# A change to a kernel

A Trainium2 kernel in Tile for eight cores. Each change is traced through the code before it is run; then its result is given, and at the end why.

## The inputs

From the reference program:

~~~python
kernel_name = 'mk_xattn_seq_d1_seqx_r4_5ea32c'
_drawn_inputs = setup_float32
def setup_float32(seed: int=0):
    np.random.seed(seed)
    _w = jnp.asarray
    def _rec_inputs():
        import jax
        import jax.numpy as jnp
        _rk = jax.random.key(0)
        x = -0.000125 + 0.9999 * jax.random.normal(jax.random.fold_in(_rk, 1), (32, 128, 1024), jnp.float32)
        _lenS = 128 - jax.random.randint(jax.random.fold_in(_rk, 7), (32,), 0, max(1, 128 // 4) + 1, jnp.int32)
        _lenS2 = 128 - jax.random.randint(jax.random.fold_in(_rk, 8), (32,), 0, max(1, 128 // 4) + 1, jnp.int32)
        _ctx_4096P = jax.random.normal(jax.random.fold_in(_rk, 11), (32, 16, 1024), jnp.float32)
        _ctx_4096c = jax.random.dirichlet(jax.random.fold_in(_rk, 511), 0.3 * jnp.ones((16,), jnp.float32), (32, 128))
        _ctx_4096t = jnp.einsum('bsk,bkd->bsd', _ctx_4096c, _ctx_4096P)
        _ctx_4096t = _ctx_4096t * jax.lax.rsqrt(jnp.mean(jnp.square(_ctx_4096t)) + 1e-12) * 0.953939
        ctx_4096 = -1.52775e-05 + 0.999936 * (_ctx_4096t + 0.3 * jax.random.normal(jax.random.fold_in(_rk, 611), (32, 128, 1024), jnp.float32))
        return (x, ctx_4096)
    x, ctx_4096 = _rec_inputs()
    def _L0_xattn_setup():
        import jax, jax.numpy as jnp
        import numpy as np
        NUM_HEADS = 8
        EPS = 1e-05
        def _conv1x1(W, b, t):
            return jnp.einsum('oc,bcl->bol', W, t) + b[None, :, None]
        key = jax.random.key(0)
        ks = jax.random.split(key, 12)
        B, C, E, L = (16, 128, 128, 1024)
        s = lambda k, shape, sc=1.0: jax.random.normal(k, shape, dtype=jnp.float32) * sc
        return {'x': s(ks[0], (B, E, L)), 'y': s(ks[1], (B, C, L)), 'Wq': s(ks[2], (E, C), 0.02), 'bq': jnp.zeros((E,), jnp.float32), 'Wk': s(ks[3], (E, C), 0.02), 'bk': jnp.zeros((E,), jnp.float32), 'Wv': s(ks[4], (E, E), 0.02), 'bv': jnp.zeros((E,), jnp.float32), 'Wo': s(ks[5], (E, E), 0.02), 'bo': jnp.zeros((E,), jnp.float32), 'gn_w': jnp.ones((E,), jnp.float32), 'gn_b': jnp.zeros((E,), jnp.float32)}
    _L0_xattn_all = _L0_xattn_setup()
    _L0_xattn_in = {k: v for k, v in _L0_xattn_all.items() if k in ('Wq', 'bq', 'Wk', 'bk', 'Wv', 'bv', 'Wo', 'bo', 'gn_w', 'gn_b')}
    del _L0_xattn_all
    return {'x': x, 'ctx_4096': ctx_4096, 'L0_xattn_Wq': _L0_xattn_in['Wq'], 'L0_xattn_bq': _L0_xattn_in['bq'], 'L0_xattn_Wk': _L0_xattn_in['Wk'], 'L0_xattn_bk': _L0_xattn_in['bk'], 'L0_xattn_Wv': _L0_xattn_in['Wv'], 'L0_xattn_bv': _L0_xattn_in['bv'], 'L0_xattn_Wo': _L0_xattn_in['Wo'], 'L0_xattn_bo': _L0_xattn_in['bo'], 'L0_xattn_gn_w': _L0_xattn_in['gn_w'], 'L0_xattn_gn_b': _L0_xattn_in['gn_b']}
def setup_float32(seed=0):
    import zlib
    import numpy as np
    out = dict(_drawn_inputs(seed))
    spreads = {'L0_xattn_bq': (0.0, 0.575),
     'L0_xattn_bk': (0.0, 0.575),
     'L0_xattn_bv': (0.0, 0.678),
     'L0_xattn_bo': (0.0, 0.1),
     'L0_xattn_gn_w': (1.0, 0.2),
     'L0_xattn_gn_b': (0.0, 0.1)}
    factors = {'ctx_4096': 4.089, 'L0_xattn_Wq': 2.903, 'L0_xattn_Wk': 2.724}
    for name, (base, spread) in spreads.items():
        noise = np.random.default_rng([zlib.crc32(name.encode()), seed]).standard_normal(out[name].shape)
        drawn = base * np.exp(spread * noise) if base else spread * noise
        out[name] = jnp.asarray(drawn.astype(out[name].dtype))
    for name, factor in factors.items():
        out[name] = (out[name] * factor).astype(out[name].dtype)
    return out
def setup_inputs():
    return {k: jnp.asarray(v).astype(jnp.bfloat16) for k, v in setup_float32(0).items()}
~~~

## The kernel

This version passes the check below.

~~~python
import concourse.bass as bass
import concourse.tile as tile
from concourse import mybir
from concourse.libnrt import PhysicalAddress
from concourse.replica_groups import logical_to_physical_core_id, get_dma_mask_from_physical
ALL = ("core_a", "core_b", "hbm")
FP = mybir.dt.float32
BF = mybir.dt.bfloat16
ALU = mybir.AluOpType
ACTF = mybir.ActivationFunctionType
NB = 4
L = 1024
E = 128
EPS = 1e-5
ORDER = (1, 4, 2, 5, 3, 6, 7)
def input_shard_spec():
    return {"x": (ALL, None, None), "ctx_4096": (ALL, None, None)}
def kernel(tc, ins, outs):
    nc = tc.nc
    x, y = ins["x"], ins["ctx_4096"]
    w = {k: ins["L0_xattn_" + k][:] for k in ("Wq", "bq", "Wk", "bk", "Wv", "bv", "Wo", "bo", "gn_w", "gn_b")}
    out = outs[0]
    PE, DVE, ACT, POOL = nc.tensor, nc.vector, nc.scalar, nc.gpsimd
    with (
        tc.sbuf_pool(name="const", bufs=1) as cp,
        tc.sbuf_pool(name="data", bufs=1) as dp,
        tc.sbuf_pool(name="work", bufs=2) as wp,
        tc.psum_pool(name="ps", bufs=1) as pp,
    ):
        land = {(r, j): dp.tile([E, L], BF, name=f"land{r}_{j}") for r in range(1, 8) for j in range(NB)}
        ob = [dp.tile([E, L], BF, name=f"ob{j}") for j in range(NB)]
        xs = [dp.tile([E, L], BF, name=f"x{j}") for j in range(NB)]
        ys = [[dp.tile([E, 512], BF, name=f"y{j}_{h}") for h in range(2)] for j in range(NB)]
        wqk = cp.tile([E, 2, E], BF, name="wqk")
        wv = cp.tile([E, E], BF, name="wv")
        wo = cp.tile([E, E], BF, name="wo")
        nc.sync.dma_start(out=wqk[:, 0, :], in_=w["Wq"])
        nc.scalar.dma_start(out=wqk[:, 1, :], in_=w["Wk"])
        nc.sync.dma_start(out=ys[0][0][:], in_=y[0][:, 0:512])
        nc.sync.dma_start(out=ys[0][1][:], in_=y[0][:, 512:1024])
        brow = cp.tile([E, 2, 2, E], BF, name="brow")
        bbc = cp.tile([E, 2, 2, E], BF, name="bbc")
        POOL.memset(brow[:], 0.0)
        ident = cp.tile([E, E], BF, name="ident")
        POOL.memset(ident[:], 1.0)
        POOL.affine_select(
            out=ident[:], in_=ident[:], pattern=[[-1, E]], compare_op=ALU.is_equal, fill=0.0, base=0, channel_multiplier=1
        )
        for i, k in enumerate(("bq", "bk")):
            for t in range(2):
                nc.gpsimd.dma_start(out=brow[0:1, t, i, :], in_=w[k][None, :])
        nc.scalar.dma_start(out=wo[:], in_=w["Wo"])
        nc.scalar.dma_start(out=wv[:], in_=w["Wv"])
        nc.sync.dma_start(out=xs[0][:], in_=x[0])
        cols = cp.tile([E, 4], BF, name="cols")
        for i, k in enumerate(("bv", "bo", "gn_w", "gn_b")):
            nc.gpsimd.dma_start(out=cols[:, i : i + 1], in_=w[k][:, None])
        ACT.preload_act_table_set("natural_log_exp_and_others")
        for j in range(1, NB):
            for h in range(2):
                nc.sync.dma_start(out=ys[j][h][:], in_=y[j][:, h * 512 : (h + 1) * 512])
            nc.sync.dma_start(out=xs[j][:], in_=x[j])
        pid = nc.sync.partition_id()
        mask = cp.tile([E, 8, 16], FP, name="mask")
        POOL.memset(mask[:], 0.0)
        POOL.affine_select(
            out=mask[:], in_=mask[:], pattern=[[-16, 8], [0, 16]], compare_op=ALU.is_ge, fill=-1e30, base=0, channel_multiplier=1
        )
        POOL.affine_select(
            out=mask[:], in_=mask[:], pattern=[[16, 8], [0, 16]], compare_op=ALU.is_ge, fill=-1e30, base=15, channel_multiplier=-1
        )
        row1 = cp.tile([E, E], BF, name="row1")
        DVE.memset(row1[:], 0.0)
        DVE.memset(row1[0:1, :], 1.0)
        avg = cp.tile([E, E], FP, name="avg")
        DVE.memset(avg[:], 1.0 / (E * L))
        eps = cp.tile([E, 1], FP, name="eps")
        DVE.memset(eps[:], EPS)
        xT = [cp.tile([E, 8, 130], BF, name=f"xT{i}") for i in range(2)]
        for t in xT:
            DVE.memset(t[:, :, 128:130], 1.0)
        wqkT = cp.tile([E, 2, E], BF, name="wqkT")
        woT = cp.tile([E, E], BF, name="woT")
        tp = pp.tile([E, 2, E], BF, tag="xt", name="tp")
        for i in range(2):
            PE.transpose(tp[:, i, :], wqk[:, i, :], ident[:])
        DVE.tensor_copy(wqkT[:], tp[:])
        tb = pp.tile([E, 2, 2, E], FP, tag="qk", bufs=2, name="tb")
        PE.matmul(tb[:], row1[:], brow[:], start=True, stop=True)
        DVE.tensor_copy(bbc[:], tb[:])
        tp2 = pp.tile([E, E], BF, tag="xt", name="tp2")
        PE.transpose(tp2[:], wo[:], ident[:])
        ACT.copy(woT[:], tp2[:])
        groups = [list(range(8))]
        with tc.collective(
            replica_groups=groups, shared_outs=[t[:] for t in land.values()], sems=7 * NB
        ) as cc:
            sem = {rj: cc.sems[i] for i, rj in enumerate(land)}
            for j in range(NB):
                qk = []
                for c in range(4):
                    ps = pp.tile([E, 2, 2, E], FP, tag="qk", bufs=2, name="qkp")
                    sb = wp.tile([E, 2, 2, E], BF, tag=f"qk{c}", name="qks")
                    on_act = c % 2 == 1
                    if on_act:
                        PE.matmul(ps[:], row1[:], brow[:], start=True, stop=False)
                    for t in range(2):
                        l0 = (c % 2) * 256 + t * 128
                        PE.matmul(
                            ps[:, t], ys[j][c // 2][:, l0 : l0 + 128], wqkT[:], start=not on_act, stop=(not on_act) or t == 1,
                        )
                    if on_act:
                        ACT.copy(sb[:], ps[:])
                    else:
                        DVE.tensor_tensor(sb[:], ps[:], bbc[:], ALU.add)
                    qk.append(sb)
                sp = pp.tile([E, E], FP, tag="sm", bufs=2, name="sp")
                for t in range(8):
                    s = qk[t // 2]
                    PE.matmul(sp[:], s[:, t % 2, 0, :], s[:, t % 2, 1, :], start=t == 0, stop=t == 7)
                op = pp.tile([E, 2, 512], FP, tag="op", name="op")
                for h in range(2):
                    PE.matmul(op[:, h, :], ident[:], xs[j][:, h * 512 : (h + 1) * 512], start=True, stop=False, skip_group_check=True)
                xp = pp.tile([E, 8, E], BF, tag="xt", name="xp")
                for t in range(8):
                    PE.transpose(xp[:, t, :], xs[j][:, t * 128 : (t + 1) * 128], ident[:])
                xt = xT[j % 2]
                ACT.copy(xt[:, 0:4, 0:128], xp[:, 0:4, :])
                DVE.tensor_copy(xt[:, 4:8, 0:128], xp[:, 4:8, :])
                gp = pp.tile([E, 130], FP, tag="xt", name="gp")
                for t in range(8):
                    PE.matmul(gp[:], xt[:, t, 0:128], xt[:, t, :], start=t == 0, stop=t == 7)
                gx = wp.tile([E, 130], BF, name="gx")
                ACT.copy(gx[:], gp[:])
                ms = wp.tile([E, E], FP, name="ms")
                nmax = wp.tile([E, 1], FP, name="nmax")
                DVE.tensor_tensor_reduce(
                    ms[:], sp[:], mask[:].rearrange("p a b -> p (a b)"), -1.0 / float(E) ** 0.5, 3e38, ALU.add, ALU.min, nmax[:]
                )
                ex = wp.tile([E, E], BF, name="ex")
                den = wp.tile([E, 1], FP, name="den")
                ACT.activation(ex[:], ms[:], ACTF.Exp, bias=nmax[:], scale=-1.0, accum_out=den[:])
                rden = wp.tile([E, 1], FP, name="rden")
                DVE.reciprocal(rden[:], den[:])
                won = wp.tile([E, E], BF, name="won")
                DVE.tensor_scalar(won[:], woT[:], rden[:], None, ALU.mult)
                p1 = pp.tile([E, E], FP, tag="sm", bufs=2, name="p1")
                PE.matmul(p1[:], ex[:], won[:], start=True, stop=True)
                p1s = wp.tile([E, E], BF, name="p1s")
                ACT.copy(p1s[:], p1[:])
                mp = pp.tile([E, E], FP, tag="sm", bufs=2, name="mp")
                PE.matmul(mp[:], wv[:], p1s[:], start=True, stop=True)
                mt = wp.tile([E, E], BF, name="mt")
                ACT.copy(mt[:], mp[:])
                mti = wp.tile([E, E], FP, name="mti")
                DVE.tensor_tensor(mti[:], mp[:], ident[:], ALU.add)
                vp = pp.tile([E, E], FP, tag="sm", bufs=2, name="vp")
                PE.matmul(vp[:], gx[:, 0:128], ident[:], start=True, stop=False)
                PE.matmul(vp[:], gx[:, 0:128], mt[:], start=False, stop=True)
                cs = pp.tile([E, 2], FP, tag="st", name="cs")
                PE.matmul(cs[:, 0:1], p1s[:], cols[:, 0:1], start=True, stop=True)
                PE.matmul(cs[:, 1:2], ident[:], gx[:, 128:129], start=True, stop=False)
                PE.matmul(cs[:, 1:2], mt[:], gx[:, 128:129], start=False, stop=True)
                for h in range(2):
                    PE.matmul(op[:, h, :], mt[:], xs[j][:, h * 512 : (h + 1) * 512], start=False, stop=True, skip_group_check=True)
                cv = wp.tile([E, 1], FP, name="cv")
                DVE.tensor_tensor(cv[:], cs[:, 0:1], cols[:, 1:2], ALU.add)
                st = wp.tile([E, 2], FP, name="st")
                DVE.scalar_tensor_tensor(st[:, 0:1], cv[:], float(L), cs[:, 1:2], ALU.mult, ALU.add)
                t1 = wp.tile([E, 1], FP, name="t1")
                DVE.tensor_tensor(t1[:], st[:, 0:1], cs[:, 1:2], ALU.add)
                t2 = wp.tile([E, 1], FP, name="t2")
                DVE.tensor_tensor(t2[:], t1[:], cv[:], ALU.mult)
                vm = wp.tile([E, E], FP, name="vm")
                DVE.tensor_tensor_reduce(vm[:], vp[:], mti[:], 1.0, t2[:], ALU.mult, ALU.add, st[:, 1:2])
                tot = pp.tile([E, 2], FP, tag="st", name="tot")
                PE.matmul(tot[:], avg[:], st[:], start=True, stop=True)
                ts = wp.tile([E, 2], FP, name="ts")
                DVE.tensor_copy(ts[:], tot[:])
                nv = wp.tile([E, 1], FP, name="nv")
                DVE.scalar_tensor_tensor(nv[:], ts[:, 0:1], ts[:, 0:1], ts[:, 1:2], ALU.mult, ALU.subtract)
                ln = wp.tile([E, 1], FP, name="ln")
                ACT.activation(ln[:], nv[:], ACTF.Ln, bias=eps[:], scale=-1.0)
                rstd = wp.tile([E, 1], FP, name="rstd")
                ACT.activation(rstd[:], ln[:], ACTF.Exp, scale=-0.5)
                cm = wp.tile([E, 1], FP, name="cm")
                DVE.tensor_tensor(cm[:], cv[:], ts[:, 0:1], ALU.subtract)
                sc = wp.tile([E, 1], FP, name="sc")
                DVE.tensor_tensor(sc[:], rstd[:], cols[:, 2:3], ALU.mult)
                bi = wp.tile([E, 1], FP, name="bi")
                DVE.scalar_tensor_tensor(bi[:], cm[:], sc[:], cols[:, 3:4], ALU.mult, ALU.add)
                ACT.activation(ob[j][:, 0:512], op[:, 0, :], ACTF.Identity, bias=bi[:], scale=sc[:])
                DVE.tensor_scalar(ob[j][:, 512:1024], op[:, 1, :], sc[:], bi[:], ALU.mult, ALU.add)
                for arm in tc.SwitchCoreId([mybir.EngineType.Pool]):
                    rank = arm.logical % 8
                    root = logical_to_physical_core_id(arm.logical - rank, arm.node_id_4)
                    pa = PhysicalAddress.from_phys(root, node_id=arm.node_id_4)
                    if rank == 0:
                        if j == 0:
                            cc.wait_entry_barrier(synchronizes=[t[:] for t in land.values()])
                        for r in range(1, 8):
                            src = logical_to_physical_core_id(arm.logical + r, arm.node_id_4)
                            n = get_dma_mask_from_physical(src, root).bit_count()
                            cc.wait_inc(sem[r, j], n, acquire=[land[r, j][:]])
                    else:
                        cc.remote_dma(
                            land[rank, j][:],
                            ob[j][:],
                            remote_sem=sem[rank, j],
                            pid=pa.pnc,
                            routing_id=pa.rid,
                            dma_engine_mask=get_dma_mask_from_physical(int(arm) % 128, root),
                        )
        with tc.If(pid == 0):
            for j in range(NB):
                nc.sync.dma_start(out=out[j], in_=ob[j][:])
                for r in ORDER:
                    nc.sync.dma_start(out=out[r * NB + j], in_=land[r, j][:])
~~~

## The check

Each version is built for the chip and then run in the instruction-level simulator with its race detector on. The run must end, and the outputs must be finite and agree with the reference within bounds. A version can fail by a data race, a semaphore race, a deadlock, NaN or inf, wrong values, a read of memory that it has not written, or a refusal by the build. The simulator fills memory that was never written with NaN and refuses most reads of bytes that still belong to an earlier tile. Tile gives a tile its slot at its first write; tiles of one tag take their slots in the order in which the code first writes them, while other ready work may be reordered; a deadlock over slots is found when the kernel is built.

## Change 1, to the kernel above

~~~diff
--- before.py
+++ after.py
@@ -1,3 +1,5 @@
+import ml_dtypes
+import numpy as np
 import concourse.bass as bass
 import concourse.tile as tile
 from concourse import mybir
@@ -8,6 +10,7 @@
 BF = mybir.dt.bfloat16
 ALU = mybir.AluOpType
 ACTF = mybir.ActivationFunctionType
+ENG = mybir.EngineType
 NB = 4
 L = 1024
 E = 128
@@ -20,7 +23,10 @@
     x, y = ins["x"], ins["ctx_4096"]
     w = {k: ins["L0_xattn_" + k][:] for k in ("Wq", "bq", "Wk", "bk", "Wv", "bv", "Wo", "bo", "gn_w", "gn_b")}
     out = outs[0]
-    PE, DVE, ACT, POOL = nc.tensor, nc.vector, nc.scalar, nc.gpsimd
+    PE, DVE, ACT = nc.tensor, nc.vector, nc.scalar
+    head = np.arange(E) // 16
+    table = np.concatenate([np.eye(E), np.where(head[:, None] == head[None, :], 0.0, -1e30)], axis=1)
+    table = nc.inline_tensor(table.astype(ml_dtypes.bfloat16), name="ident_mask")
     with (
         tc.sbuf_pool(name="const", bufs=1) as cp,
         tc.sbuf_pool(name="data", bufs=1) as dp,
@@ -31,167 +37,173 @@
         ob = [dp.tile([E, L], BF, name=f"ob{j}") for j in range(NB)]
         xs = [dp.tile([E, L], BF, name=f"x{j}") for j in range(NB)]
         ys = [[dp.tile([E, 512], BF, name=f"y{j}_{h}") for h in range(2)] for j in range(NB)]
+        def load_y(eng, j, h):
+            eng.dma_start(out=ys[j][h][:], in_=y[j][:, h * 512 : (h + 1) * 512])
+        im = cp.tile([E, 2 * E], BF, name="im")
+        ident, mask = im[:, 0:E], im[:, E : 2 * E]
         wqk = cp.tile([E, 2, E], BF, name="wqk")
         wv = cp.tile([E, E], BF, name="wv")
         wo = cp.tile([E, E], BF, name="wo")
+        bbc = cp.tile([E, 2, E], BF, name="bbc")
+        cols = cp.tile([E, 4], BF, name="cols")
+        nc.scalar.dma_start(out=im[:], in_=table[:])
         nc.sync.dma_start(out=wqk[:, 0, :], in_=w["Wq"])
         nc.scalar.dma_start(out=wqk[:, 1, :], in_=w["Wk"])
-        nc.sync.dma_start(out=ys[0][0][:], in_=y[0][:, 0:512])
-        nc.sync.dma_start(out=ys[0][1][:], in_=y[0][:, 512:1024])
-        brow = cp.tile([E, 2, 2, E], BF, name="brow")
-        bbc = cp.tile([E, 2, 2, E], BF, name="bbc")
-        POOL.memset(brow[:], 0.0)
-        ident = cp.tile([E, E], BF, name="ident")
-        POOL.memset(ident[:], 1.0)
-        POOL.affine_select(
-            out=ident[:], in_=ident[:], pattern=[[-1, E]], compare_op=ALU.is_equal, fill=0.0, base=0, channel_multiplier=1
-        )
+        load_y(nc.sync, 0, 0)
+        load_y(nc.scalar, 0, 1)
         for i, k in enumerate(("bq", "bk")):
-            for t in range(2):
-                nc.gpsimd.dma_start(out=brow[0:1, t, i, :], in_=w[k][None, :])
+            nc.gpsimd.dma_start(out=bbc[:, i, :], in_=w[k].partition_broadcast(E))
+        nc.sync.dma_start(out=xs[0][:], in_=x[0])
         nc.scalar.dma_start(out=wo[:], in_=w["Wo"])
-        nc.scalar.dma_start(out=wv[:], in_=w["Wv"])
-        nc.sync.dma_start(out=xs[0][:], in_=x[0])
-        cols = cp.tile([E, 4], BF, name="cols")
+        nc.sync.dma_start(out=wv[:], in_=w["Wv"])
         for i, k in enumerate(("bv", "bo", "gn_w", "gn_b")):
             nc.gpsimd.dma_start(out=cols[:, i : i + 1], in_=w[k][:, None])
         ACT.preload_act_table_set("natural_log_exp_and_others")
         for j in range(1, NB):
             for h in range(2):
-                nc.sync.dma_start(out=ys[j][h][:], in_=y[j][:, h * 512 : (h + 1) * 512])
+                load_y(nc.sync, j, h)
             nc.sync.dma_start(out=xs[j][:], in_=x[j])
         pid = nc.sync.partition_id()
-        mask = cp.tile([E, 8, 16], FP, name="mask")
-        POOL.memset(mask[:], 0.0)
-        POOL.affine_select(
-            out=mask[:], in_=mask[:], pattern=[[-16, 8], [0, 16]], compare_op=ALU.is_ge, fill=-1e30, base=0, channel_multiplier=1
-        )
-        POOL.affine_select(
-            out=mask[:], in_=mask[:], pattern=[[16, 8], [0, 16]], compare_op=ALU.is_ge, fill=-1e30, base=15, channel_multiplier=-1
-        )
+        zero = cp.tile([E, 512], BF, name="zero")
+        DVE.memset(zero[:], 0.0)
         row1 = cp.tile([E, E], BF, name="row1")
         DVE.memset(row1[:], 0.0)
         DVE.memset(row1[0:1, :], 1.0)
         avg = cp.tile([E, E], FP, name="avg")
         DVE.memset(avg[:], 1.0 / (E * L))
-        eps = cp.tile([E, 1], FP, name="eps")
-        DVE.memset(eps[:], EPS)
+        navg = cp.tile([E, E], FP, name="navg")
+        DVE.memset(navg[:], -1.0 / (E * L))
         xT = [cp.tile([E, 8, 130], BF, name=f"xT{i}") for i in range(2)]
         for t in xT:
             DVE.memset(t[:, :, 128:130], 1.0)
         wqkT = cp.tile([E, 2, E], BF, name="wqkT")
         woT = cp.tile([E, E], BF, name="woT")
-        tp = pp.tile([E, 2, E], BF, tag="xt", name="tp")
-        for i in range(2):
-            PE.transpose(tp[:, i, :], wqk[:, i, :], ident[:])
-        DVE.tensor_copy(wqkT[:], tp[:])
-        tb = pp.tile([E, 2, 2, E], FP, tag="qk", bufs=2, name="tb")
-        PE.matmul(tb[:], row1[:], brow[:], start=True, stop=True)
-        DVE.tensor_copy(bbc[:], tb[:])
-        tp2 = pp.tile([E, E], BF, tag="xt", name="tp2")
-        PE.transpose(tp2[:], wo[:], ident[:])
-        ACT.copy(woT[:], tp2[:])
+        bias2 = bbc[:].unsqueeze(1).to_broadcast([E, 2, 2, E])
+        B = [{} for _ in range(NB)]
+        def mm(j, c, on_act):
+            ps = B[j]["qp", c] = pp.tile([E, 2, 2, E], FP, tag="qk", bufs=3, name="qkp")
+            if on_act:
+                PE.matmul(ps[:], row1[:], bias2, start=True, stop=False)
+            for t in range(2):
+                l0 = (c % 2) * 256 + t * 128
+                PE.matmul(
+                    ps[:, t], ys[j][c // 2][:, l0 : l0 + 128], wqkT[:], start=not on_act, stop=(not on_act) or t == 1,
+                )
+        def ev(j, c, on_act):
+            ps = B[j]["qp", c]
+            sb = B[j]["qk", c] = wp.tile([E, 2, 2, E], BF, tag=f"qk{c}", name="qks")
+            if on_act:
+                ACT.copy(sb[:], ps[:])
+            else:
+                DVE.tensor_tensor(sb[:], ps[:], bias2, ALU.add)
+        def scores(j, cs):
+            if "sp" not in B[j]:
+                B[j]["sp"] = pp.tile([E, E], FP, tag="S", name="sp")
+            for c in cs:
+                s = B[j]["qk", c]
+                for t in range(2):
+                    PE.matmul(
+                        B[j]["sp"][:], s[:, t, 0, :], s[:, t, 1, :], start=(c, t) == (0, 0), stop=(c, t) == (3, 1),
+                    )
+        def xtr(j):
+            xp = B[j]["xp"] = pp.tile([E, 8, E], BF, tag="xt", name="xp")
+            for t in range(8):
+                PE.transpose(xp[:, t, :], xs[j][:, t * 128 : (t + 1) * 128], ident)
+        def xev(j, h, on_act):
+            o, i = xT[j % 2][:, 4 * h : 4 * h + 4, 0:128], B[j]["xp"][:, 4 * h : 4 * h + 4, :]
+            ACT.copy(o, i) if on_act else DVE.tensor_copy(o, i)
+        def gram(j):
+            gp = B[j]["gp"] = pp.tile([E, 130], FP, tag="xt", name="gp")
+            xt = xT[j % 2]
+            for t in range(8):
+                PE.matmul(gp[:], xt[:, t, 0:128], xt[:, t, :], start=t == 0, stop=t == 7)
+        def gev(j):
+            gx = B[j]["gx"] = wp.tile([E, 130], BF, name="gx")
+            ACT.copy(gx[:], B[j]["gp"][:])
+        def resid(j):
+            op = B[j]["op"] = pp.tile([E, 2, 512], FP, tag="op", name="op")
+            for h in range(2):
+                PE.matmul(op[:, h, :], ident, xs[j][:, h * 512 : (h + 1) * 512], start=True, stop=False, skip_group_check=True)
+        def rowmax(j):
+            ms = B[j]["ms"] = wp.tile([E, E], FP, name="ms")
+            nmax = B[j]["nmax"] = wp.tile([E, 1], FP, name="nmax")
+            DVE.tensor_tensor_reduce(ms[:], B[j]["sp"][:], mask, -1.0 / float(E) ** 0.5, 3e38, ALU.add, ALU.min, nmax[:])
+        def expo(j):
+            ex = B[j]["ex"] = wp.tile([E, E], BF, name="ex")
+            den = B[j]["den"] = wp.tile([E, 1], FP, name="den")
+            ACT.activation(ex[:], B[j]["ms"][:], ACTF.Exp, bias=B[j]["nmax"][:], scale=-1.0, accum_out=den[:])
+        def won_(j):
+            won = B[j]["won"] = wp.tile([E, E], BF, name="won")
+            rden = wp.tile([E, 1], FP, name="rden")
+            DVE.reciprocal(rden[:], B[j]["den"][:])
+            DVE.tensor_scalar(won[:], woT[:], rden[:], None, ALU.mult)
+        def p1(j):
+            p = B[j]["p1"] = pp.tile([E, E], FP, tag="sm", name="p1")
+            PE.matmul(p[:], B[j]["ex"][:], B[j]["won"][:], start=True, stop=True)
+        def p1ev(j):
+            p1s = B[j]["p1s"] = wp.tile([E, E], BF, name="p1s")
+            ACT.copy(p1s[:], B[j]["p1"][:])
+        def mp(j):
+            m = B[j]["mp"] = pp.tile([E, E], FP, tag="sm", name="mp")
+            PE.matmul(m[:], wv[:], B[j]["p1s"][:], start=True, stop=True)
+        def mev(j):
+            mt = B[j]["mt"] = wp.tile([E, E], BF, name="mt")
+            ACT.copy(mt[:], B[j]["mp"][:])
+            mti = B[j]["mti"] = wp.tile([E, E], FP, name="mti")
+            DVE.tensor_tensor(mti[:], B[j]["mp"][:], ident, ALU.add)
+        def cvec(j):
+            st = B[j]["vp"] = pp.tile([E, 144], FP, tag="sm", name="vp")
+            gx, mt = B[j]["gx"], B[j]["mt"]
+            PE.matmul(st[:, 128:129], B[j]["p1s"][:], cols[:, 0:1], start=True, stop=True, skip_group_check=True)
+            PE.matmul(st[:, 129:130], ident, gx[:, 128:129], start=True, stop=False, skip_group_check=True)
+            PE.matmul(st[:, 129:130], mt[:], gx[:, 128:129], start=False, stop=True, skip_group_check=True)
+            PE.matmul(st[:, 0:128], gx[:, 0:128], ident, start=True, stop=False, skip_group_check=True)
+            PE.matmul(st[:, 0:128], gx[:, 0:128], mt[:], start=False, stop=True, skip_group_check=True)
+        def mx(j):
+            for h in range(2):
+                PE.matmul(
+                    B[j]["op"][:, h, :], B[j]["mt"][:], xs[j][:, h * 512 : (h + 1) * 512], start=False, stop=True, skip_group_check=True
+                )
+        def sums(j):
+            vp = B[j]["vp"]
+            vm = wp.tile([E, E], FP, name="vm")
+            st = B[j]["st"] = wp.tile([E, 3], FP, name="st")
+            cv = B[j]["cv"] = wp.tile([E, 1], FP, name="cv")
+            t1 = wp.tile([E, 1], FP, name="t1")
+            DVE.tensor_tensor_reduce(vm[:], vp[:, 0:128], B[j]["mti"][:], 1.0, 0.0, ALU.mult, ALU.add, st[:, 1:2])
+            DVE.tensor_tensor(cv[:], vp[:, 128:129], cols[:, 1:2], ALU.add)
+            DVE.scalar_tensor_tensor(st[:, 0:1], cv[:], float(L), vp[:, 129:130], ALU.mult, ALU.add)
+            DVE.tensor_tensor(t1[:], st[:, 0:1], vp[:, 129:130], ALU.add)
+            DVE.tensor_tensor(st[:, 2:3], t1[:], cv[:], ALU.mult)
+        def total(j):
+            vp, st = B[j]["vp"], B[j]["st"]
+            PE.matmul(vp[:, 132:134], avg[:], st[:, 0:2], start=True, stop=False, skip_group_check=True)
+            PE.matmul(vp[:, 133:134], avg[:], st[:, 2:3], start=False, stop=True, skip_group_check=True)
+            PE.matmul(vp[:, 134:135], navg[:], st[:, 0:1], start=True, stop=True, skip_group_check=True)
+        def affine(j):
+            vp = B[j]["vp"]
+            mean, e2, nmean = vp[:, 132:133], vp[:, 133:134], vp[:, 134:135]
+            var, ve, sc, cm, bi = (wp.tile([E, 1], FP, name=n) for n in ("var", "ve", "sc", "cm", "bi"))
+            DVE.tensor_scalar(var[:], mean, nmean, e2, ALU.mult, ALU.add)
+            DVE.tensor_scalar(ve[:], var[:], 0.0, EPS, ALU.max, ALU.add)
+            ln, rstd = (wp.tile([E, 1], FP, name=n) for n in ("ln", "rstd"))
+            ACT.activation(ln[:], ve[:], ACTF.Ln)
+            ACT.activation(rstd[:], ln[:], ACTF.Exp, scale=-0.5)
+            DVE.tensor_tensor(cm[:], B[j]["cv"][:], nmean, ALU.add)
+            DVE.tensor_tensor(sc[:], rstd[:], cols[:, 2:3], ALU.mult)
+            DVE.scalar_tensor_tensor(bi[:], cm[:], sc[:], cols[:, 3:4], ALU.mult, ALU.add)
+            B[j]["sc"], B[j]["bi"] = sc, bi
+        def apply(j):
+            op, sc, bi = B[j]["op"], B[j]["sc"], B[j]["bi"]
+            ACT.activation(ob[j][:, 0:512], op[:, 0, :], ACTF.Identity, bias=bi[:], scale=sc[:])
+            DVE.tensor_scalar(ob[j][:, 512:1024], op[:, 1, :], sc[:], bi[:], ALU.mult, ALU.add)
         groups = [list(range(8))]
         with tc.collective(
             replica_groups=groups, shared_outs=[t[:] for t in land.values()], sems=7 * NB
         ) as cc:
             sem = {rj: cc.sems[i] for i, rj in enumerate(land)}
-            for j in range(NB):
-                qk = []
-                for c in range(4):
-                    ps = pp.tile([E, 2, 2, E], FP, tag="qk", bufs=2, name="qkp")
-                    sb = wp.tile([E, 2, 2, E], BF, tag=f"qk{c}", name="qks")
-                    on_act = c % 2 == 1
-                    if on_act:
-                        PE.matmul(ps[:], row1[:], brow[:], start=True, stop=False)
-                    for t in range(2):
-                        l0 = (c % 2) * 256 + t * 128
-                        PE.matmul(
-                            ps[:, t], ys[j][c // 2][:, l0 : l0 + 128], wqkT[:], start=not on_act, stop=(not on_act) or t == 1,
-                        )
-                    if on_act:
-                        ACT.copy(sb[:], ps[:])
-                    else:
-                        DVE.tensor_tensor(sb[:], ps[:], bbc[:], ALU.add)
-                    qk.append(sb)
-                sp = pp.tile([E, E], FP, tag="sm", bufs=2, name="sp")
-                for t in range(8):
-                    s = qk[t // 2]
-                    PE.matmul(sp[:], s[:, t % 2, 0, :], s[:, t % 2, 1, :], start=t == 0, stop=t == 7)
-                op = pp.tile([E, 2, 512], FP, tag="op", name="op")
-                for h in range(2):
-                    PE.matmul(op[:, h, :], ident[:], xs[j][:, h * 512 : (h + 1) * 512], start=True, stop=False, skip_group_check=True)
-                xp = pp.tile([E, 8, E], BF, tag="xt", name="xp")
-                for t in range(8):
-                    PE.transpose(xp[:, t, :], xs[j][:, t * 128 : (t + 1) * 128], ident[:])
-                xt = xT[j % 2]
-                ACT.copy(xt[:, 0:4, 0:128], xp[:, 0:4, :])
-                DVE.tensor_copy(xt[:, 4:8, 0:128], xp[:, 4:8, :])
-                gp = pp.tile([E, 130], FP, tag="xt", name="gp")
-                for t in range(8):
-                    PE.matmul(gp[:], xt[:, t, 0:128], xt[:, t, :], start=t == 0, stop=t == 7)
-                gx = wp.tile([E, 130], BF, name="gx")
-                ACT.copy(gx[:], gp[:])
-                ms = wp.tile([E, E], FP, name="ms")
-                nmax = wp.tile([E, 1], FP, name="nmax")
-                DVE.tensor_tensor_reduce(
-                    ms[:], sp[:], mask[:].rearrange("p a b -> p (a b)"), -1.0 / float(E) ** 0.5, 3e38, ALU.add, ALU.min, nmax[:]
-                )
-                ex = wp.tile([E, E], BF, name="ex")
-                den = wp.tile([E, 1], FP, name="den")
-                ACT.activation(ex[:], ms[:], ACTF.Exp, bias=nmax[:], scale=-1.0, accum_out=den[:])
-                rden = wp.tile([E, 1], FP, name="rden")
-                DVE.reciprocal(rden[:], den[:])
-                won = wp.tile([E, E], BF, name="won")
-                DVE.tensor_scalar(won[:], woT[:], rden[:], None, ALU.mult)
-                p1 = pp.tile([E, E], FP, tag="sm", bufs=2, name="p1")
-                PE.matmul(p1[:], ex[:], won[:], start=True, stop=True)
-                p1s = wp.tile([E, E], BF, name="p1s")
-                ACT.copy(p1s[:], p1[:])
-                mp = pp.tile([E, E], FP, tag="sm", bufs=2, name="mp")
-                PE.matmul(mp[:], wv[:], p1s[:], start=True, stop=True)
-                mt = wp.tile([E, E], BF, name="mt")
-                ACT.copy(mt[:], mp[:])
-                mti = wp.tile([E, E], FP, name="mti")
-                DVE.tensor_tensor(mti[:], mp[:], ident[:], ALU.add)
-                vp = pp.tile([E, E], FP, tag="sm", bufs=2, name="vp")
-                PE.matmul(vp[:], gx[:, 0:128], ident[:], start=True, stop=False)
-                PE.matmul(vp[:], gx[:, 0:128], mt[:], start=False, stop=True)
-                cs = pp.tile([E, 2], FP, tag="st", name="cs")
-                PE.matmul(cs[:, 0:1], p1s[:], cols[:, 0:1], start=True, stop=True)
-                PE.matmul(cs[:, 1:2], ident[:], gx[:, 128:129], start=True, stop=False)
-                PE.matmul(cs[:, 1:2], mt[:], gx[:, 128:129], start=False, stop=True)
-                for h in range(2):
-                    PE.matmul(op[:, h, :], mt[:], xs[j][:, h * 512 : (h + 1) * 512], start=False, stop=True, skip_group_check=True)
-                cv = wp.tile([E, 1], FP, name="cv")
-                DVE.tensor_tensor(cv[:], cs[:, 0:1], cols[:, 1:2], ALU.add)
-                st = wp.tile([E, 2], FP, name="st")
-                DVE.scalar_tensor_tensor(st[:, 0:1], cv[:], float(L), cs[:, 1:2], ALU.mult, ALU.add)
-                t1 = wp.tile([E, 1], FP, name="t1")
-                DVE.tensor_tensor(t1[:], st[:, 0:1], cs[:, 1:2], ALU.add)
-                t2 = wp.tile([E, 1], FP, name="t2")
-                DVE.tensor_tensor(t2[:], t1[:], cv[:], ALU.mult)
-                vm = wp.tile([E, E], FP, name="vm")
-                DVE.tensor_tensor_reduce(vm[:], vp[:], mti[:], 1.0, t2[:], ALU.mult, ALU.add, st[:, 1:2])
-                tot = pp.tile([E, 2], FP, tag="st", name="tot")
-                PE.matmul(tot[:], avg[:], st[:], start=True, stop=True)
-                ts = wp.tile([E, 2], FP, name="ts")
-                DVE.tensor_copy(ts[:], tot[:])
-                nv = wp.tile([E, 1], FP, name="nv")
-                DVE.scalar_tensor_tensor(nv[:], ts[:, 0:1], ts[:, 0:1], ts[:, 1:2], ALU.mult, ALU.subtract)
-                ln = wp.tile([E, 1], FP, name="ln")
-                ACT.activation(ln[:], nv[:], ACTF.Ln, bias=eps[:], scale=-1.0)
-                rstd = wp.tile([E, 1], FP, name="rstd")
-                ACT.activation(rstd[:], ln[:], ACTF.Exp, scale=-0.5)
-                cm = wp.tile([E, 1], FP, name="cm")
-                DVE.tensor_tensor(cm[:], cv[:], ts[:, 0:1], ALU.subtract)
-                sc = wp.tile([E, 1], FP, name="sc")
-                DVE.tensor_tensor(sc[:], rstd[:], cols[:, 2:3], ALU.mult)
-                bi = wp.tile([E, 1], FP, name="bi")
-                DVE.scalar_tensor_tensor(bi[:], cm[:], sc[:], cols[:, 3:4], ALU.mult, ALU.add)
-                ACT.activation(ob[j][:, 0:512], op[:, 0, :], ACTF.Identity, bias=bi[:], scale=sc[:])
-                DVE.tensor_scalar(ob[j][:, 512:1024], op[:, 1, :], sc[:], bi[:], ALU.mult, ALU.add)
-                for arm in tc.SwitchCoreId([mybir.EngineType.Pool]):
+            def send(j):
+                for arm in tc.SwitchCoreId([ENG.Pool]):
                     rank = arm.logical % 8
                     root = logical_to_physical_core_id(arm.logical - rank, arm.node_id_4)
                     pa = PhysicalAddress.from_phys(root, node_id=arm.node_id_4)
@@ -211,6 +223,67 @@
                             routing_id=pa.rid,
                             dma_engine_mask=get_dma_mask_from_physical(int(arm) % 128, root),
                         )
+            with tc.manual_schedule(engines={ENG.PE, ENG.DVE, ENG.Activation}):
+                wm = pp.tile([E, 512], FP, tag="S", name="wm")
+                for _ in range(5):
+                    PE.matmul(wm[:], zero[:, 0:128], zero[:], start=True, stop=True)
+                tp = pp.tile([E, 2, E], BF, tag="xt", name="tp")
+                for i in range(2):
+                    PE.transpose(tp[:, i, :], wqk[:, i, :], ident)
+                DVE.tensor_copy(wqkT[:], tp[:])
+                for c in range(4):
+                    mm(0, c, c % 2 == 1)
+                    ev(0, c, c % 2 == 1)
+                scores(0, [0, 1])
+                xtr(0)
+                xev(0, 0, True)
+                xev(0, 1, False)
+                scores(0, [2, 3])
+                rowmax(0)
+                tp2 = pp.tile([E, E], BF, tag="sm", name="tp2")
+                PE.transpose(tp2[:], wo[:], ident)
+                ACT.copy(woT[:], tp2[:])
+                gram(0)
+                resid(0)
+                for j in range(NB):
+                    n = j + 1 if j + 1 < NB else None
+                    expo(j)
+                    if n:
+                        for c in range(3):
+                            mm(n, c, c != 1)
+                    if j == 0:
+                        gev(0)
+                    won_(j)
+                    p1(j)
+                    if n:
+                        ev(n, 0, True)
+                    p1ev(j)
+                    if n:
+                        ev(n, 1, False)
+                        xtr(n)
+                    mp(j)
+                    mev(j)
+                    if n:
+                        xev(n, 0, False)
+                        ev(n, 2, True)
+                    cvec(j)
+                    mx(j)
+                    sums(j)
+                    if n:
+                        mm(n, 3, True)
+                        ev(n, 3, True)
+                    total(j)
+                    affine(j)
+                    if n:
+                        scores(n, [0, 1, 2, 3])
+                    apply(j)
+                    if n:
+                        xev(n, 1, False)
+                        rowmax(n)
+                        gram(n)
+                        gev(n)
+                        resid(n)
+                    send(j)
         with tc.If(pid == 0):
             for j in range(NB):
                 nc.sync.dma_start(out=out[j], in_=ob[j][:])
~~~

### Trace

1. The diff in order.
 - Imports and `ENG`: names only.
 - `table`: a [128, 256] bf16 inline DRAM tensor, identity beside the mask.
 - Loads: `im` replaces the Pool-built `ident` and `mask`. `bbc` becomes [E, 2, E], filled by broadcast DMA. `brow`, `tb` and `eps` go. Queues are reshuffled.
 - Constants: `zero` and `navg` are added.
 - Helpers: the loop body is split into functions over `B[j]`. PSUM tags become `qk` (bufs=3), `S`, `xt`, `op`, `sm`. `cs` and `tot` move into columns of `vp`.
 - The variance is computed straight from PSUM.
 - `send`: the old arm code as a function.
 - The new body runs under `tc.manual_schedule` for PE, DVE and Activation, software-pipelined over j.

2. PSUM space. A `qk` tile is 2·2·128·4 = 2048 B, so three slots take 3 banks. `S` holds `wm` (512 fp32), 1 bank. `xt` holds `xp` (8·128·2 = 2048 B), 1 bank. `op` takes 2 and `sm` takes 1. The sum is 3+1+1+2+1 = 8, exactly what the Trainium skill's PSUM page gives. SBUF: `zero` adds about 1 KiB and `navg` 512 B, against roughly 80 KiB of data tiles; no pressure.

3. Who writes the new names before their first read? `im` comes from one scalar-queue DMA over all 256 columns, and both `ident` and `mask` are slices of it. `bbc[:, i, :]` is written for i = 0, 1 on all 128 partitions by `partition_broadcast(E)`. `zero`, `navg`, `avg` and `row1` come from DVE memsets. Every reader is a tracked access, so each waits for its writer.

4. Mask values. `head[:, None] == head[None, :]` gives 0 inside each 16-block and -1e30 outside, the same set as the two affine selects. Rounding -1e30 to bf16 leaves it huge; times -0.088 it is about 8.8e28, and `Exp` with scale -1 gives 0. The row minimum still comes from a diagonal-block entry.

5. The bias path. `bias2` has shape [E, 2, 2, E] with step 0 in dim 1. With it as moving operand, `row1` is 1 only on partition 0, so the product is `bbc[0]` on every output row; the other rows are finite and multiplied by 0. Its size is 512 columns, one bank. The following `start=False` matmuls add where the bits are set. On DVE, `ps` is the only PSUM input. The flags must agree between `mm` and `ev`: for j=0 both use `c % 2 == 1`. Later trips use True, False, True from `c != 1` against `ev(n,0,True)`, `ev(n,1,False)`, `ev(n,2,True)`, and c=3 is True in both. Bias is added exactly once everywhere.

6. Does the fixed order deadlock over slots? It cannot if no tile's last use is written after the first write of the tile that takes its slot.
 - `qk`: tiles 0,1,2,3 of j=0 are each evacuated at once. In trip 0, tiles (1,0),(1,1),(1,2) take three drained slots. `mm(1,3)` needs the slot of (1,0), (1,1) or (1,2), and `ev(1,0)`, `ev(1,1)` and `ev(1,2)` all stand earlier. Trips 1 and 2 repeat; trip 3 has none.
 - `S`: `wm`, then `sp(0)`; `scores(1)` follows `rowmax(0)`.
 - `xt`: `tp`, `xp(0)`, `gp(0)`; `gev(0)` stands before `xtr(1)`. Both `xev(1)` halves precede `gram(1)`, and `gev(1)` precedes `xtr(2)`.
 - `sm`: `tp2` is copied, then `p1`, `p1ev`, `mp`, `mev`, `vp`; `affine(j)` ends before `p1(j+1)`.
 - `op`: `apply(j)` precedes `resid(n)`.
 All dependencies point backward in the text, so three in-order queues cannot form a cycle here.

7. SBUF work tiles, bufs=2. `ms(1)` is written in trip 0 after `expo(0)`; `gx(1)` after `cvec(0)`; `qks` for n after the j readers, or in the second slot. `xT[n % 2]`: image 2 reuses `xT[0]` after `gram(0)`. The five names of the generator expression are distinct.

8. Written-bits in `vp`, the dense place. Column 128 is written with start. Column 129 starts, clearing the bank's bits but not column 128's data, then accumulates at once. Columns 0:128 start, then accumulate at once. No group's second half follows a foreign `start`. In `total`, 132:134 starts, then 133 accumulates with its bit set, and only afterwards does 134 start. Each column ends correct, since the skill's PSUM page says `first_mm` clears bits and leaves data readable.

9. `op` and `sp` have long-open groups. `resid(n)` starts both banks of `op`, and `mx(n)` accumulates a trip later; only `op` matmuls touch those banks. `scores(0, [0, 1])` leaves `S` open across `xtr(0)`, which writes `xt`. In the prologue `gram(0)` and `tp2` use `xt` and `sm`. No foreign clear reaches either.

10. Bank collision: could `total`'s first matmul, needing only st columns 0 and 1, run beside DVE's `t1` read of `vp[:, 129:130]`? The column ranges differ but the bank is shared. Tile orders same-bank accesses by two engines within one tensor, in the order written, so the matmul waits. The same rule covers the ACT and DVE reads of `mp` and of `xp`.

11. Arithmetic of the statistics. st0 = L·cv + s, st1 = the quadratic sum, st2 = (st0 + s)·cv. Column 133 = avg·(st1 + st2), the old seeded value. Column 134 is minus the mean. `var = mean·nmean + e2`, so E2 minus mean². Clamping at 0 and adding EPS equals the old Ln argument apart from the clamp, so Ln sees at least 1e-5. `cm = cv + nmean` matches the old subtraction.

12. Operand legality. `var` reads one PSUM tensor and two fp32 PSUM pointer scalars; the skill's PSUM page says pointer scalars do not count toward the one-tensor limit. `cv`, `t1`, `cm` and st0 each take one PSUM tensor. `vp[:, 0:128]` pairs with SBUF `mti`. Pool has no PSUM operand.

13. Collective lines. `send(j)` keeps `sem[rank, j]`, the seven waits per j, the `j == 0` entry barrier and `ob[j]` as source; `apply(j)` precedes it and only Pool enters the switch. The reading side `tc.If(pid == 0)` is unchanged. How `manual_schedule` treats Pool is not printed, and Pool is not in its set.

14. Weighing. The riskiest new access is the shared `vp` bank: five matmuls, DVE reads, then three more matmuls. It closes by the group order `start=True` then immediate `start=False`, and by same-bank ordering. Slots, banks, biases and values all close. Remaining doubt lies in builder calls such as `inline_tensor` and `to_broadcast`. The forecast is a pass.

Verdict before the run: it passes the check (chance of passing: 84 in 100).

### Result

The version passed the check.

## Why change 1 passed

A near version was refused by the build:

~~~text
ValueError: I-347: both tensor inputs of this Vector instruction are in PSUM, and the engine takes the second as zeros. Copy one of them to SBUF first
I-347 was traced at kernel.py:219
~~~

From that version to this one:

~~~diff
--- before.py
+++ after.py
@@ -135,5 +135,7 @@
         def won_(j):
             won = B[j]["won"] = wp.tile([E, E], BF, name="won")
-            DVE.tensor_scalar(won[:], woT[:], B[j]["den"][:], None, ALU.divide)
+            rden = wp.tile([E, 1], FP, name="rden")
+            DVE.reciprocal(rden[:], B[j]["den"][:])
+            DVE.tensor_scalar(won[:], woT[:], rden[:], None, ALU.mult)
         def p1(j):
             p = B[j]["p1"] = pp.tile([E, E], FP, tag="sm", name="p1")
@@ -183,8 +185,11 @@
             mean, e2, nmean = vp[:, 132:133], vp[:, 133:134], vp[:, 134:135]
             var, ve, sc, cm, bi = (wp.tile([E, 1], FP, name=n) for n in ("var", "ve", "sc", "cm", "bi"))
-            DVE.scalar_tensor_tensor(var[:], mean, nmean, e2, ALU.mult, ALU.add)
+            DVE.tensor_scalar(var[:], mean, nmean, e2, ALU.mult, ALU.add)
             DVE.tensor_scalar(ve[:], var[:], 0.0, EPS, ALU.max, ALU.add)
-            DVE.tensor_scalar(sc[:], ve[:], -0.5, cols[:, 2:3], ALU.pow, ALU.mult)
+            ln, rstd = (wp.tile([E, 1], FP, name=n) for n in ("ln", "rstd"))
+            ACT.activation(ln[:], ve[:], ACTF.Ln)
+            ACT.activation(rstd[:], ln[:], ACTF.Exp, scale=-0.5)
             DVE.tensor_tensor(cm[:], B[j]["cv"][:], nmean, ALU.add)
+            DVE.tensor_tensor(sc[:], rstd[:], cols[:, 2:3], ALU.mult)
             DVE.scalar_tensor_tensor(bi[:], cm[:], sc[:], cols[:, 3:4], ALU.mult, ALU.add)
             B[j]["sc"], B[j]["bi"] = sc, bi
~~~

The easiest place to break is `affine`, which now reads its statistics directly from PSUM: `mean`, `e2` and `nmean` are columns 132, 133 and 134 of the same `vp` tile.

The deciding rule is on the Trainium skill's PSUM page. A VectorE instruction may take at most one tensor input from PSUM; given two, the second reads as zeros without an error. Pointer scalars do not count.

The passing line is `DVE.tensor_scalar(var[:], mean, nmean, e2, ALU.mult, ALU.add)`. Only `mean` is a tensor there; `nmean` and `e2` are [E, 1] fp32 pointer scalars, and they share a dtype.

The near version had `DVE.scalar_tensor_tensor(var[:], mean, nmean, e2, ALU.mult, ALU.add)`, where `mean` and `e2` are both tensors in PSUM. The message states that fault for instruction I-347 but prints no operands. The diff singles out this line: the other two removed calls read `woT` and `ve`, which are SBUF tiles, and every unchanged line is also in the version that passed.

On a chip (not run), the page's rule would make `e2` zero and `var` minus the squared mean. The clamp would then turn that into 0, so the scale would be finite but wrong.

The rest of `vp` holds because each `start=True` column group that accumulates is finished before the next start in that bank.

The trace in hindsight. Step 12 decided the case: it counted one PSUM tensor and two pointer scalars for `var`, which is the point the near version's message turns on. Step 14 ranked the `vp` written-bits as riskiest instead; step 8 closes that too, with five matmuls in `cvec` and three in `total`. The recount of step 2 stands at 3+1+1+2+1 = 8 banks. The pass settles for the build and simulator the doubts of steps 13 and 14: `inline_tensor`, `to_broadcast` and the handling of Pool beside `manual_schedule`, whose lines are not printed.

To carry over. When a change makes Vector instructions read PSUM columns directly instead of an SBUF copy, count the tensor inputs in PSUM for each one: one is allowed, and pointer scalars do not count, so the choice between `tensor_scalar` and `scalar_tensor_tensor` can decide legality.
